# A change to a kernel

A Trainium2 kernel in raw Bass. Each change is traced through the code before it is run; then its result is given, and at the end why.

## The inputs

From the reference program:

~~~python
kernel_name = 'mk_recurrent_d2_jaxref_r8_d9c046'
~~~

The reference program's inputs, by name, type and shape:

~~~text
L0_attn_x: float32 [4, 1024, 128]
L0_attn_Wq: float32 [128, 128]
L0_attn_bq: float32 [128]
L0_attn_Wk: float32 [128, 128]
L0_attn_bk: float32 [128]
L0_attn_Wv: float32 [128, 128]
L0_attn_bv: float32 [128]
L0_attn_Wo: float32 [128, 128]
L0_attn_bo: float32 [128]
L0_attn_rel_table: float32 [255, 8]
L0_ffn_gate_w: float32 [128, 8]
L0_ffn_gate_b: float32 [8]
L0_ffn_expert_w: float32 [8, 128, 128]
L0_ffn_expert_b: float32 [8, 128]
L1_attn_Wq: float32 [128, 128]
L1_attn_Wk: float32 [128, 128]
L1_attn_Wv: float32 [128, 128]
L1_attn_Wo: float32 [128, 128]
L1_attn_lq1: float32 [8]
L1_attn_lk1: float32 [8]
L1_attn_lq2: float32 [8]
L1_attn_lk2: float32 [8]
L1_ffn_router_w: float32 [8, 128]
L1_ffn_w1: float32 [8, 256, 128]
L1_ffn_b1: float32 [8, 256]
L1_ffn_w2: float32 [8, 128, 256]
L1_ffn_b2: float32 [8, 128]
~~~

## The kernel

This version passes the check below. Parts that the changes do not touch are left out, as marked.

~~~python
import concourse.bass as bass
from concourse import mybir
from collections import namedtuple
from contextlib import ExitStack
import numpy as np
F32 = mybir.dt.float32
BF16 = mybir.dt.bfloat16
ALU = mybir.AluOpType
ACT = mybir.ActivationFunctionType
AX = mybir.AxisListType
P = 128
B, S, D = 4, 1024, 128
T = B * S
GROUP = 512
GT = GROUP // P
GROUPS = T // GROUP
H = 16
DH = 8
PAIRS = H // 2
NB = S // P
SLOTS = 6
QPART = [0, 0, 0, 1, 2, 1]
KPART = [1, 2, 0, 0, 0, 1]
QRUNS = [(0, 0, 3, 1), (1, 3, 2, 2), (2, 4, 1, 1)]
KRUNS = [(0, 2, 3, 1), (1, 0, 2, 5), (2, 1, 1, 1)]
ROWS = SLOTS * DH
HALF = P // 2
# ... lines 28 to 34 left out
E = 8
FF = 256
LAMBDA_INIT = 0.8 - 0.6 * float(np.exp(-0.3 * 6))
EPS = 1e-5
# ... lines 39 to 41 left out
CLAMP = 1e18
# ... lines 43 to 47 left out
def position_table_rows(rel):
# ... lines 49 to 51 left out
    for a in range(2):
        rows = rel[np.clip(HALF * a + MAXLEN - 1 - v - late, 0, 2 * MAXLEN - 2)].T
        out[HALF * a:HALF * a + ROWS] = np.tile(rows, (SLOTS, 1))
# ... lines 55 to 78 left out
        for k, step in enumerate(steps):
# ... lines 80 to 124 left out
        if it.kind in ("max", "maxt", "near", "mb", "exp"):
# ... lines 126 to 132 left out
        elif it.kind in ("nsub", "nexp"):
# ... lines 134 to 136 left out
        elif it.kind in ("mrow", "oback", "oturn"):
# ... lines 138 to 159 left out
def build(nc, ins, out):
    ctx = ExitStack()
    with ctx:
        def sb(name, shape, dt=F32):
            return ctx.enter_context(nc.sbuf_tensor(name, shape, dt))
        def sem(name):
            return ctx.enter_context(nc.semaphore(name))
        def dram(name, shape, dt=F32):
            return nc.dram_tensor(name, shape, dt, kind="Internal").ap()
        bank = ctx.enter_context(nc.psum_tensor("bank", [P, 8, 512], F32))
        eye = sb("eye", [P, P])
# ... lines 171 to 175 left out
        col = sb("col", [P, 5])
        bk2 = sb("bk2", [P, 2])
# ... lines 178 to 186 left out
        for layer in range(2):
            w["o", layer] = sb(f"wo{layer}", [P, P])
        gate_w = [sb("gate_w0", [P, E]), sb("gate_w1", [P, E])]
        out_b = [sb("out_b0", [E, P]), sb("out_b1", [E, P])]
        KS = sb("KS", [P, 2, 2, PAIRS, S], BF16)
        QS = sb("QS", [P, QR, PAIRS, 2, P], BF16)
        QN = sb("QN", [KD, NR, PAIRS, HALF, 2, 2], BF16)
        QP = sb("QP", [KD, NR, HALF, H, 2], BF16)
        VV = sb("VV", [P, 2, NB, 168])
# ... lines 196 to 202 stand in the diff
        setup_done = sem("setup_done")
        lam_exp = sem("lam_exp")
        lam_sum = sem("lam_sum")
        setup = ctx.enter_context(ExitStack())
        def setup_sb(name, shape, dt=F32):
            return setup.enter_context(nc.sbuf_tensor(name, shape, dt))
        mask_f = setup_sb("mask_f", [P, 2, P])
# ... lines 210 to 221 left out
        with nc.Block() as block:
            @block.sync
            def _(sp):
                for dst, src in loads:
                    sp.dma_start(dst, src).then_inc(weights_in, 16)
# ... lines 227 to 241 left out
            def _(dve):
# ... lines 243 to 259 left out
                dve.tensor_reduce(lam_s[:, 0:2], lam_w[:, :, :], AX.X, ALU.add).then_inc(lam_sum, 1)
# ... lines 261 to 263 left out
                dve.tensor_scalar(lam_s[:, 3:4], lam_s[:, 2:3], -LAMBDA_INIT, None, ALU.add).then_inc(setup_done, 1)
# ... lines 265 to 270 left out
        def rsqrt(eng, y, v, t, fused):
            i32 = mybir.dt.int32
            eng.tensor_scalar(y.bitcast(i32), v.bitcast(i32), -0.5, float(0x5F3759DF), ALU.mult, ALU.add)
            for _ in range(3):
                eng.drain()
                if fused:
                    eng.scalar_tensor_tensor(t, y, -0.5, y, ALU.mult, ALU.mult)
                    eng.drain()
                    eng.tensor_tensor(t, t, v, ALU.mult)
                    eng.drain()
                    eng.scalar_tensor_tensor(y, t, 1.5, y, ALU.add, ALU.mult)
                else:
                    eng.tensor_tensor(t, y, y, ALU.mult)
                    eng.drain()
                    eng.tensor_tensor(t, t, v, ALU.mult)
                    eng.drain()
                    eng.tensor_scalar(t, t, -0.5, 1.5, ALU.mult, ALU.add)
                    eng.drain()
                    eng.tensor_tensor(y, y, t, ALU.mult)
            eng.drain()
        def token_stage(layer, x_src, stage):
# ... lines 292 to 297 stand in the diff
            X = local("X", [P, GT, P])
            stats = local("stats", [P, GT, 6])
# ... lines 300 to 306 stand in the diff
            PARTS = local("PARTS", [P, 3, 3, GROUP], BF16)
            VA = local("VA", [P, GT, HV, VD + 1])
            LG = local("LG", [P, GT, E])
            L2 = local("L2", [P, GT, E])
            SEL = local("SEL", [P, GT, E])
            OH = local("OH", [P, 2, GT, E])
            MX = local("MX", [P, 4, GT])
            C = local("C", [P, 2, GT, E])
# ... lines 315 to 323 stand in the diff
            proj_psum, proj_used = sem(n + "proj_psum"), sem(n + "proj_used")
            f_ready, p1_ready, r_ready, p2_ready = (sem(n + s) for s in ("f_ready", "p1_ready", "r_ready", "p2_ready"))
            parts_ready, v_ready, qk_stored, v_stored = (sem(n + s) for s in ("parts_ready", "v_ready", "qk_stored", "v_stored"))
            logits_psum, c_ready, ct_psum, ct_ready, bias_psum, bias_used = (
                sem(n + s) for s in ("logits_psum", "c_ready", "ct_psum", "ct_ready", "bias_psum", "bias_used"))
# ... lines 329 to 334 stand in the diff
                w[name, layer] = local(f"w{name}", [P, P])
            if layer == 0:
                exp_w = local("exp_w", [P, E, P])
                expert_loads = [(exp_w[:, :, :], ins["expert_w"])]
            else:
                w1 = local("w1", [P, E, FF])
# ... lines 341 to 371 stand in the diff
                                           ALU.subtract).then_inc(r_ready, 1)
# ... lines 373 to 383 stand in the diff
                    def store_v(f):
                        sp.wait_ge(v_ready, f + 1)
                        sp.dma_start(v_v[f], VA[:, :, :, :].rearrange("p t h d -> p t (h d)")).then_inc(v_stored, 16)
# ... lines 387 to 398 stand in the diff
                    for name in "qkv":
                        sp.dma_start(w[name, layer][:, :], ins[f"W{name}{layer}"]).then_inc(proj_in, 16)
                    for to, src in expert_loads:
                        sp.dma_start(to, src).then_inc(expert_in, 16)
                    sp.wait_ge(v_ones, 1)
                    for c in range(2):
                        store_v(c)
                        store_qk(0, c)
                    with sp.Fori(1, B) as b:
                        for c in range(2):
                            store_v(2 * b + c)
                            store_gate(2 * b + c - 2)
                            store_qk(b, c)
# ... lines 412 to 418 stand in the diff
                    if layer == 0:
                        act.wait_ge(setup_done, 2)
                    def body(kind, f, p, k):
                        if kind == "expert" and layer == 1:
                            if k == 0 and type(f) is int and f == 0:
# ... lines 424 to 468 stand in the diff
                    if layer == 0:
                        pe.wait_ge(weights_in, LOADED)
                        pe.wait_ge(setup_done, 2)
                    pe.wait_ge(proj_in, 48)
                    def tile(p, t):
                        return XT[:, p, t * P:(t + 1) * P]
# ... lines 475 to 543 stand in the diff
                    def spread(a):
                        return a[:, :, None].broadcast_to([P, GT, E])
                    def pick(scores, best, one_hot):
                        dve.tensor_reduce(best, scores, AX.X, ALU.max)
                        dve.drain()
                        dve.tensor_tensor(SEL[:, :, :], scores, spread(best), ALU.is_equal)
                        dve.drain()
                        dve.tensor_tensor(SEL[:, :, :], SEL[:, :, :], rank[:, :, :], ALU.mult)
                        dve.drain()
                        dve.tensor_reduce(MX[:, 3, :], SEL[:, :, :], AX.X, ALU.max)
# ... lines 554 to 560 stand in the diff
                        dve.drain()
# ... lines 562 to 587 stand in the diff
                                                         bv[:, :].rearrange("p (h d) -> p h d", d=DH), ALU.add)
                        else:
                            last = dve.tensor_copy(VA[:, :, :, 0:2 * DH], vp)
                        last.then_inc(proj_used, 1)
                        dve.drain()
                        dve.sem_inc(v_ready, 1)
                    def route(f, p):
                        dve.wait_ge(logits_psum, f + 1)
                        lp = bank[:, SMALL, 0:GT * E].rearrange("p (t e) -> p t e", e=E)
                        if layer == 0:
                            for t in range(GT):
                                dve.tensor_tensor(LG[:, t, :], lp[:, t], gate_b[:, :], ALU.add)
                        else:
                            dve.tensor_copy(LG[:, :, :], lp)
                        dve.drain()
                        pick(LG[:, :, :], MX[:, 0, :], OH[:, 0, :, :])
                        if layer == 0:
                            dve.tensor_copy(C[:, p, :, :], OH[:, 0, :, :]).then_inc(c_ready, 1)
                        else:
                            dve.scalar_tensor_tensor(L2[:, :, :], OH[:, 0, :, :], -BIG, LG[:, :, :], ALU.mult, ALU.add)
                            dve.drain()
                            pick(L2[:, :, :], MX[:, 1, :], OH[:, 1, :, :])
                            dve.tensor_tensor(MX[:, 2, :], MX[:, 1, :], MX[:, 0, :], ALU.subtract).then_inc(diff_ready, 1)
                    def router_weights(f, p):
                        dve.wait_ge(lean_ready, f + 1)
                        dve.tensor_scalar(MX[:, 1, :], lean[:, :], -0.5, 0.5, ALU.mult, ALU.add)
                        dve.tensor_scalar(MX[:, 2, :], lean[:, :], 0.5, 0.5, ALU.mult, ALU.add)
                        dve.drain()
                        dve.tensor_tensor(LG[:, :, :], OH[:, 0, :, :], spread(MX[:, 1, :]), ALU.mult)
                        dve.tensor_tensor(L2[:, :, :], OH[:, 1, :, :], spread(MX[:, 2, :]), ALU.mult)
# ... lines 618 to 624 stand in the diff
                            dve.wait_ge(y_psum, f * E + k + 1)
                            for t in range(GT):
                                last = dve.scalar_tensor_tensor(ACC[:, p, t, :], bank[:, YB + k % 2, t * P:(t + 1) * P],
                                                                C[:, p, t, k:k + 1], ACC[:, p, t, :], ALU.mult, ALU.add)
                            last.then_inc(y_used, 1)
                            if k == E - 1:
                                dve.drain()
                                dve.sem_inc(acc_ready, 1)
                        if kind == "gate" and layer == 1:
                            dve.wait_ge(ge_ready, f + 1)
# ... lines 635 to 646 stand in the diff
        def attention_stage(layer, x_src, dst, stage):
            plan = attention_plan(layer)
            n = f"a{layer}_"
            def local(name, shape, dt=F32):
                return stage.enter_context(nc.sbuf_tensor(f"{n}{name}", shape, dt))
            EX = local("EX", [P, ER, H, P])
# ... lines 653 to 675 left out
            kv_in = [sem(n + f"kv_in{i}") for i in range(2)]
            q_in = [sem(n + f"q_in{i}") for i in range(QR)]
            m_in = [sem(n + f"m_in{i}") for i in range(QR)]
            max_psum, max_used = sem(n + "max_psum"), sem(n + "max_used")
            perm_done, pm_ready = sem(n + "perm_done"), sem(n + "pm_ready")
            m_ready, m_psum, m_split = sem(n + "m_ready"), sem(n + "m_psum"), sem(n + "m_split")
            act_psum, act_done, av_done = sem(n + "act_psum"), sem(n + "act_done"), sem(n + "av_done")
            nsub_done, nexp_done, av_last = sem(n + "nsub_done"), sem(n + "nexp_done"), sem(n + "av_last")
            o_copied, ob_psum, o_normed, ot_psum, ot_ready, s_psum = (
                sem(n + s) for s in ("o_copied", "ob_psum", "o_normed", "ot_psum", "ot_ready", "s_psum"))
            misc_used = sem(n + "misc_used")
            on_ready = sem(n + "on_ready")
            xg_in = [sem(n + f"xg_in{i}") for i in range(2)]
            final_done = sem(n + "final_done")
            stored = [sem(n + f"stored{i}") for i in range(2)]
# ... lines 691 to 694 left out
            x_v = x_src.rearrange("(u p) d -> u p d", p=P)
# ... lines 696 to 717 left out
            def near_scores(pe, it):
                r = it.u % NR
                for b in range(2):
                    out_b = bank[:, 2 * it.n + b, :].rearrange("p (q c) -> p q c", c=2 * H)
# ... lines 722 to 731 left out
            def far_scores(pe, it, rows):
                masked = layer == 1 and block_of(it.u) == it.jb
                for k in range(4):
                    for hh in range(2):
                        pair = 4 * it.part + k
# ... lines 737 to 739 left out
                if masked:
                    for hh in range(2):
                        last = pe.matmul(bank[:, 2 * it.n + hh, :].rearrange("p (h i) -> p h i", h=4), eye_b[:, :],
                                         mask_b[:, 1:2, :].broadcast_to([P, 4, P]), start=False, stop=True,
                                         skip_group_check=True)
                return last
            def row_scores(pe, it):
# ... lines 747 to 753 left out
                if seg == 0:
                    for hh in range(2):
                        last = pe.matmul(bank[:, 2 * it.n + hh, :].rearrange("p (h j) -> p h j", h=4), eye_b[:, :],
                                         mask_b[:, 0:1, :].broadcast_to([P, 4, P]), start=False, stop=True,
                                         skip_group_check=True)
                return last
            with nc.Block() as block:
                @block.sync
                def _(sp):
                    def load_q(u):
                        r, i0 = u % QR, block_of(u) * P
# ... lines 765 to 776 stand in the diff
                    load_q(0)
                    load_kv(0)
                    for u in range(1, QR):
                        load_q(u)
                    load_kv(1)
                    for it in plan:
                        u = it.u
                        if it.kind == "msplit":
                            sp.wait_ge(m_split, u + 1)
# ... lines 786 to 790 left out
                        if it.kind == "ocopy":
                            sp.wait_ge(o_copied, u + 1)
# ... lines 793 to 796 left out
                        if it.kind == "final":
                            sp.wait_ge(final_done, u + 1)
# ... lines 799 to 801 left out
                            else:
                                natural = dst.rearrange("(u a i) d -> u i a d", a=2, i=HALF)[row_of(u)]
                                sp.dma_start(natural, XO[:, u % 2, :]).then_inc(stored[u % 2], 16)
                    for r in range(2):
                        sp.wait_ge(stored[r], 16 * UNITS // 2)
                @block.gpsimd
                def _(pool):
                    def load_xg(u):
                        if u >= 2:
                            pool.wait_ge(final_done, u - 1)
                        pool.sem_inc(waited, 1)
                        pool.dma_start(XG[:, u % 2, 0, :], x_v[row_of(u)]).then_inc(xg_in[u % 2], 16)
# ... lines 814 to 860 left out
                def _(act):
                    for it in plan:
                        kind, u, jb, part = it.kind, it.u, it.jb, it.part
                        if kind in ("near", "mb", "exp"):
                            act.wait_ge(act_psum, it.k + 1)
                            src = slot_banks(it)
                            by_head = src.rearrange("p hh (k i) -> p hh k i", k=4)
                        if kind == "near":
                            act.activation(near_buffer(u, jb)[:, part, :], src.rearrange("p b c -> p (b c)"), ACT.Copy).then_inc(act_done, 1)
                        elif kind == "mb":
                            act.activation(as_banks(MB, part), by_head, ACT.Copy).then_inc(act_done, 1)
                        elif kind == "exp":
                            if part == 0 and it.need >= ER:
                                act.wait_ge(av_done, it.need - ER + 1)
                            act.activation(as_banks(EX[:, it.need % ER], part), by_head, ACT.Exp, scale=SCALE).then_inc(act_done, 1)
                        elif kind == "nexp":
                            act.wait_ge(nsub_done, it.need + 1)
                            sn = near_buffer(u, jb)[:, part, :]
                            act.activation(sn, sn, ACT.Exp, scale=SCALE).then_inc(nexp_done, 1)
                        elif kind == "ocopy":
                            act.wait_ge(av_last, u + 1)
                            act.activation(OS[:, :], bank[:, AV, :], ACT.Copy).then_inc(o_copied, 1)
                        elif kind == "oturned":
                            act.wait_ge(ot_psum, u + 1)
                            act.activation(OT[:, :], bank[:, MISC, 0:P], ACT.Copy).then_inc(ot_ready, 1)
                @block.tensor
                def _(pe):
# ... lines 888 to 892 left out
                    for it in plan:
                        kind, u, jb, part = it.kind, it.u, it.jb, it.part
# ... lines 895 to 897 left out
                        if kind == "near" and it.first or kind == "max" and layer == 1:
                            if u % NB == 0:
                                pe.wait_ge(kv_in[u // NB % 2], KVD * (u // NB // 2 + 1))
# ... lines 901 to 916 left out
                        elif kind == "mrow":
# ... lines 918 to 920 left out
                            pe.transpose(bank[0:H, MISC, 0:P], M[:, u % 2, :], eye[:, :]).then_inc(m_psum, 1)
# ... lines 922 to 933 left out
                        elif kind == "av":
# ... lines 935 to 951 left out
                            if not near(u, jb):
                                if it.last:
                                    pe.wait_ge(av_last, u + 1)
                                    pe.sem_inc(av_done, 1)
# ... lines 956 to 964 left out
                        elif kind == "oturn":
# ... lines 966 to 968 left out
                            pe.transpose(bank[:, MISC, 0:P], OF[:, :], eye[:, :]).then_inc(ot_psum, 1)
# ... lines 970 to 977 left out
                def _(dve):
                    for it in plan:
                        kind, u, jb, part = it.kind, it.u, it.jb, it.part
# ... lines 981 to 983 left out
                        if kind == "max" and layer == 0:
                            pm = as_banks(PM, part)
                            dve.tensor_tensor(pm, mb.rearrange("p hh (k i) -> p hh k i", k=4), pm, ALU.max).then_inc(max_used, 1)
                            if part == 1:
                                dve.drain()
                                if it.last:
                                    dve.sem_inc(pm_ready, 1)
# ... lines 991 to 998 left out
                        elif kind == "maxt":
                            dve.tensor_reduce(M[:, u % 2, :].rearrange("p (hh k) -> p k hh", hh=2)[:, 4 * part:4 * part + 4, :],
                                              mb.rearrange("p b (k hh j) -> p (b k) hh j", k=2, hh=2), AX.X, ALU.max).then_inc(max_used, 1)
# ... lines 1002 to 1059 left out
        for layer, (src, dst) in enumerate(((xf, x_mid), (x_mid, out))):
# ... lines 1061 to 1064 left out
def kernel(L0_attn_x, L0_attn_Wq, L0_attn_bq, L0_attn_Wk, L0_attn_bk, L0_attn_Wv, L0_attn_bv, L0_attn_Wo, L0_attn_bo,
# ... lines 1066 to 1101 left out
    ins = {k[3:]: nc.dram_tensor(k, v.shape, mybir.dt.from_np(v.dtype), kind="ExternalInput").ap()
# ... lines 1103 to 1107 left out
~~~

## The check

Each version is built for the chip and then run in the instruction-level simulator with its race detector on. The run must end, and the outputs must be finite and agree with the reference within bounds. A version can fail by a data race, a semaphore race, a deadlock, NaN or inf, wrong values, a read of memory that it has not written, or a refusal by the build. The simulator fills memory that was never written with NaN and refuses most reads of bytes that still belong to an earlier tile. The race detector takes semaphore waits and drains, with what follows from them, as order. Queue order serves between TensorE's matmuls and transposes, except in the row-tile case below; on another engine it does not order a compute instruction's write after an earlier compute instruction's read, whatever the distance. It also counts as data races, when nothing orders them, two engines on one PSUM bank and 32-partition quadrant, reads included; two matmuls from different row tiles of one tiling mode into one bank and quadrant; and two Pool instructions in which different Q7 cores both read or both write the same 16 partitions, the cores being counted from each operand's start partition. A wait on an engine's compute instruction covers its earlier compute instructions. Most reads of SBUF or PSUM bytes last written under another tensor's name are refused, padding included.

## Change 1, to the kernel above

~~~diff
--- before.py
+++ after.py
@@ -196,7 +196,8 @@
         newton = sb("newton", [P, 8])
         x_mid = dram("x_mid", (T, D))
         g_dram = dram("g_dram", (T, D))
-        qk_dram = dram("qk_dram", (3, B, 2, SLOTS, DH, PAIRS, S), BF16)
+        q_dram = dram("q_dram", (B, 2, SLOTS, DH, PAIRS, S), BF16)
+        k_dram = dram("k_dram", (2, B, SLOTS, 2, DH, PAIRS, S), BF16)
         v_dram = [dram("v_dram0", (T, H * (DH + 1))), dram("v_dram1", (T, PAIRS * (2 * DH + 1)))]
         weights_in = sem("weights_in")
         waited = sem("waited")
@@ -292,6 +293,7 @@
             n = f"t{layer}_"
             streams = 3 if layer == 0 else 2
             HV, VD = (H, DH) if layer == 0 else (PAIRS, 2 * DH)
+            QKS = 96 + 48 * (streams - 1)
             v_ones = sem(n + "v_ones")
             def local(name, shape, dt=F32):
                 return stage.enter_context(nc.sbuf_tensor(f"{n}{name}", shape, dt))
@@ -300,7 +302,7 @@
             mv = local("mv", [P, GT, 2])
             var = local("var", [P, GT])
             rstd = local("rstd", [P, GT])
-            XN = local("XN", [P, GT, P])
+            XN = local("XN", [P, 2, GT, P])
             XT = local("XT", [P, 2, GROUP])
             FQ = local("FQ", [P, 3, GROUP])
             FR = local("FR", [P, 3, GROUP])
@@ -315,9 +317,13 @@
             lean = local("lean", [P, GT])
             CT = local("CT", [E, GROUP])
             HM = local("HM", [P, 2, 2, GROUP])
-            ACC = local("ACC", [P, 2, GT, P])
-            GE = local("GE", [P, GT, P])
-            HA = local("HA", [P, GT, P])
+            if layer == 0:
+                CTB = local("CTB", [E, GROUP], BF16)
+                pick_e = local("pick_e", [E, E, P], BF16)
+            else:
+                ACC = local("ACC", [P, 2, GT, P])
+                GE = local("GE", [P, GT, P])
+                HA = local("HA", [P, GT, P])
             G = local("G", [P, GT, P])
             x_in, x_free = sem(n + "x_in"), sem(n + "x_free")
             xn_ready, xt_psum, xt_ready = sem(n + "xn_ready"), sem(n + "xt_psum"), sem(n + "xt_ready")
@@ -329,6 +335,8 @@
             diff_ready, lean_ready = sem(n + "diff_ready"), sem(n + "lean_ready")
             hid_psum, hid_ready = sem(n + "hid_psum"), sem(n + "hid_ready")
             y_psum, y_used = sem(n + "y_psum"), sem(n + "y_used")
+            var_ready, rstd_ready = sem(n + "var_ready"), sem(n + "rstd_ready")
+            cb_psum, cb_used, xm_ready = sem(n + "cb_psum"), sem(n + "cb_used"), sem(n + "xm_ready")
             acc_ready, ge_ready, g_ready, g_stored = (sem(n + s) for s in ("acc_ready", "ge_ready", "g_ready", "g_stored"))
             expert_in, proj_in = sem(n + "expert_in"), sem(n + "proj_in")
             for name in "qkv":
@@ -341,31 +349,44 @@
                 b1 = local("b1", [P, E, 2])
                 w2 = local("w2", [P, E, 2, P])
                 expert_loads = [(w1[:, :, :], ins["w1"]), (b1[:, :, :], ins["b1"]), (w2[:, :, :, :], ins["w2"])]
-            SMALL, QB, KB, VB, HB, YB = 0, 1, 2, 3, 4, 6
+            SMALL, PROJ, HB, YB = 0, 1, 2, 6
             x_v = x_src.rearrange("(g t p) d -> g p t d", t=GT, p=P)
             g_v = g_dram.rearrange("(g t p) d -> g p t d", t=GT, p=P)
             v_v = v_dram[layer].rearrange("(g t p) d -> g p t d", t=GT, p=P)
-            def steps(body, g, p, experts=True, front=True, gate=True):
+            def steps(body, g, p, experts=True, front=True, norm=True, gate=True):
                 for e in range(E):
                     if experts:
                         body("expert", g, p, e)
+                    if e == 1 and norm:
+                        body("stats", g + 2, p, None)
                     if e == 4 and gate:
                         body("gate", g - 1, 1 - p, None)
                     if front:
                         body("front", g + 1, 1 - p, e)
+                    if e == 6 and norm:
+                        body("norm", g + 2, p, None)
             def run(eng, body):
+                body("stats", 0, 0, None)
+                body("norm", 0, 0, None)
                 steps(body, -1, 1, experts=False, gate=False)
                 steps(body, 0, 0, gate=False)
-                with eng.Fori(0, GROUPS // 2 - 1) as pair:
+                with eng.Fori(0, GROUPS // 2 - 2) as pair:
                     steps(body, 2 * pair + 1, 1)
                     steps(body, 2 * pair + 2, 0)
-                steps(body, GROUPS - 1, 1, front=False)
+                steps(body, GROUPS - 3, 1)
+                steps(body, GROUPS - 2, 0, norm=False)
+                steps(body, GROUPS - 1, 1, front=False, norm=False)
                 body("gate", GROUPS - 1, 1, None)
             with nc.Block() as block:
                 @block.gpsimd
                 def _(pool):
                     pool.dma_start(X[:, :, :], x_v[0]).then_inc(x_in, 16)
                     pool.memset(VA[:, :, :, VD:VD + 1], 1.0).then_inc(v_ones, 1)
+                    def scale(f):
+                        pool.wait_ge(var_ready, f + 1)
+                        pool.sem_inc(waited, 1)
+                        rsqrt(pool, rstd[:, :], var[:, :], newton[:, 0:GT], fused=False)
+                        pool.sem_inc(rstd_ready, 1)
                     def parts(f):
                         pool.wait_ge(p1_ready, f + 1)
                         pool.tensor_tensor(FR[:, 0:streams, :], FQ[:, 0:streams, :], PARTS[:, 0, 0:streams, :],
@@ -373,11 +394,18 @@
                         pool.wait_ge(p2_ready, f + 1)
                         pool.tensor_tensor(PARTS[:, 2, 0:streams, :], FR[:, 0:streams, :], PARTS[:, 1, 0:streams, :],
                                            ALU.subtract).then_inc(parts_ready, 1)
-                    with pool.Fori(0, GROUPS - 1) as f:
-                        pool.wait_ge(x_free, f + 1)
+                    def load_x(f):
+                        pool.wait_ge(x_free, f)
                         pool.sem_inc(waited, 1)
-                        pool.dma_start(X[:, :, :], x_v[f + 1]).then_inc(x_in, 16)
+                        pool.dma_start(X[:, :, :], x_v[f]).then_inc(x_in, 16)
+                    scale(0)
+                    load_x(1)
+                    scale(1)
+                    with pool.Fori(0, GROUPS - 2) as f:
+                        load_x(f + 2)
                         parts(f)
+                        scale(f + 2)
+                    parts(GROUPS - 2)
                     parts(GROUPS - 1)
                 @block.sync
                 def _(sp):
@@ -387,12 +415,17 @@
                     def store_qk(b, c):
                         f, span = 2 * b + c, slice(c * GROUP, (c + 1) * GROUP)
                         sp.wait_ge(parts_ready, f + 1)
-                        for s in range(streams):
-                            for part, s0, ns, step in (QRUNS if s == 0 else KRUNS):
-                                for hh in range(2):
-                                    half = PARTS[hh * HALF:(hh + 1) * HALF, part, s, :]
-                                    sp.dma_start(qk_dram[s][b][hh, s0:s0 + step * (ns - 1) + 1:step, :, :, span].rearrange("s d p t -> (d p) s t"),
-                                                 half[:, None, :].broadcast_to([HALF, ns, GROUP])).then_inc(qk_stored, 16)
+                        for part, s0, ns, step in QRUNS:
+                            slots = slice(s0, s0 + step * (ns - 1) + 1, step)
+                            for hh in range(2):
+                                sp.dma_start(q_dram[b][hh, slots, :, :, span].rearrange("s d p t -> (d p) s t"),
+                                             PARTS[hh * HALF:(hh + 1) * HALF, part, 0, None, :].broadcast_to([HALF, ns, GROUP]))\
+                                  .then_inc(qk_stored, 16)
+                        for v in range(streams - 1):
+                            for part, s0, ns, step in KRUNS:
+                                slots = slice(s0, s0 + step * (ns - 1) + 1, step)
+                                sp.dma_start(k_dram[v][b][slots, :, :, :, span].rearrange("s h d p t -> (h d p) s t"),
+                                             PARTS[:, part, v + 1, None, :].broadcast_to([P, ns, GROUP])).then_inc(qk_stored, 16)
                     def store_gate(f):
                         sp.wait_ge(g_ready, f + 1)
                         sp.dma_start(g_v[f], G[:, :, :]).then_inc(g_stored, 16)
@@ -412,7 +445,7 @@
                     store_gate(GROUPS - 2)
                     store_gate(GROUPS - 1)
                     sp.wait_ge(v_stored, 16 * GROUPS + 1)
-                    sp.wait_ge(qk_stored, 96 * streams * GROUPS + 1)
+                    sp.wait_ge(qk_stored, QKS * GROUPS + 1)
                     sp.wait_ge(g_stored, 16 * GROUPS + 1)
                 @block.scalar
                 def _(act):
@@ -424,45 +457,52 @@
                                 act.wait_ge(expert_in, 16 * len(expert_loads))
                             for h in range(2):
                                 act.wait_ge(hid_psum, f * 2 * E + 2 * k + h + 1)
-                                act.activation(HM[:, k % 2, h, :], bank[:, HB + h, :], ACT.Gelu,
+                                act.activation(HM[:, k % 2, h, :], bank[:, HB + 2 * (k % 2) + h, :], ACT.Gelu,
                                                bias=b1[:, k, h:h + 1]).then_inc(hid_ready, 1)
                         if kind == "gate":
-                            act.wait_ge(acc_ready, f + 1)
                             if layer == 0:
+                                act.wait_ge(y_psum, f * E + E)
                                 act.wait_ge(g_stored, 16 * f + 1)
-                                act.activation(G[:, :, :], ACC[:, p, :, :], ACT.Silu).then_inc(g_ready, 1)
+                                act.activation(G[:, :, :].rearrange("p t d -> p (t d)"), bank[:, YB + p, :], ACT.Silu).then_inc(y_used, 1)
+                                act.drain()
+                                act.sem_inc(g_ready, 1)
                             else:
+                                act.wait_ge(acc_ready, f + 1)
                                 act.activation(GE[:, :, :], ACC[:, p, :, :], ACT.Tanh, scale=0.5)
                                 act.activation(HA[:, :, :], ACC[:, p, :, :], ACT.Copy, scale=0.5).then_inc(ge_ready, 1)
-                        if kind == "front" and k == 1:
+                        if kind == "front" and k == 0:
                             act.wait_ge(xt_psum, f + 1)
                             act.activation(XT[:, p, :], bank[:, SMALL, :], ACT.Copy).then_inc(xt_ready, 1)
+                        if kind == "front" and k == 1 and layer == 0:
+                            act.wait_ge(proj_psum, 3 * f + 1)
+                            act.activation(FQ[:, 0, :], bank[:, PROJ, :], ACT.Identity, bias=col[:, 0:1]).then_inc(proj_used, 1)
                         if kind == "front" and k == 2 and layer == 0:
-                            for st in range(streams):
-                                act.wait_ge(proj_psum, 3 * f + min(st, 1) + 1)
-                                bias = col[:, 0:1] if st == 0 else bk2[:, st - 1:st]
-                                last = act.activation(FQ[:, st, :], bank[:, QB + min(st, 1), :], ACT.Identity, bias=bias)
-                                if st == 0:
-                                    last.then_inc(proj_used, 1)
+                            act.wait_ge(proj_psum, 3 * f + 2)
+                            for st in range(1, streams):
+                                last = act.activation(FQ[:, st, :], bank[:, PROJ, :], ACT.Identity, bias=bk2[:, st - 1:st])
                             last.then_inc(proj_used, 1)
                             act.drain()
                             act.sem_inc(f_ready, 1)
                         if kind == "front" and k == 3:
-                            act.wait_ge(qk_stored, f * 96 * streams + 1)
+                            act.wait_ge(qk_stored, f * QKS + 1)
                             act.wait_ge(f_ready, f + 1)
                             act.activation(PARTS[:, 0, 0:streams, :], FQ[:, 0:streams, :], ACT.Copy).then_inc(p1_ready, 1)
                         if kind == "front" and k == 4 and layer == 1:
                             act.wait_ge(diff_ready, f + 1)
                             act.activation(lean[:, :], MX[:, 2, :], ACT.Tanh, scale=0.5).then_inc(lean_ready, 1)
-                        if kind == "front" and k == 6:
+                        if kind == "front" and k == 5:
                             act.wait_ge(ct_psum, f + 1)
-                            act.activation(CT[:, :], bank[0:E, SMALL, :], ACT.Copy).then_inc(ct_ready, 1)
+                            last = act.activation(CT[:, :], bank[0:E, SMALL, :], ACT.Copy)
+                            if layer == 0:
+                                last = act.activation(CTB[:, :], bank[0:E, SMALL, :], ACT.Copy)
+                            last.then_inc(ct_ready, 1)
+                        if kind == "front" and k == 6 and layer == 1:
+                            act.wait_ge(bias_psum, f + 1)
+                            act.activation(ACC[:, p, :, :].rearrange("p t d -> p (t d)"), bank[:, SMALL, :], ACT.Copy)\
+                               .then_inc(bias_used, 1)
                         if kind == "front" and k == 7:
                             act.wait_ge(r_ready, f + 1)
                             act.activation(PARTS[:, 1, 0:streams, :], FR[:, 0:streams, :], ACT.Copy).then_inc(p2_ready, 1)
-                            act.wait_ge(bias_psum, f + 1)
-                            act.activation(ACC[:, p, :, :].rearrange("p t d -> p (t d)"), bank[:, SMALL, :], ACT.Copy)\
-                               .then_inc(bias_used, 1)
                     run(act, body)
                 @block.tensor
                 def _(pe):
@@ -475,69 +515,95 @@
                     def hidden(g, p, e):
                         for h in range(2):
                             pe.wait_ge(hid_ready, g * 2 * E + 2 * e + h + 1)
-                            pe.matmul(bank[:, HB + h, :], w1[:, e, h * P:(h + 1) * P], XT[:, p, :],
+                            pe.matmul(bank[:, HB + 2 * (e % 2) + h, :], w1[:, e, h * P:(h + 1) * P], XT[:, p, :],
                                       start=True, stop=True).then_inc(hid_psum, 1)
+                    def spread_choice(g, e):
+                        pe.wait_ge(cb_used, g * (E // 2) + e // 2 + 1)
+                        for k in range(2):
+                            last = pe.matmul(bank[:, HB + e % 4 + k, :], pick_e[:, e + k, :], CTB[:, :], start=True, stop=True)
+                        last.then_inc(cb_psum, 1)
                     def body(kind, f, p, k):
-                        if kind == "expert":
+                        if kind == "expert" and layer == 0:
                             if k == 0 and type(f) is int and f == 0:
                                 pe.wait_ge(expert_in, 16 * len(expert_loads))
-                            if layer == 1:
-                                if k == 0 and type(f) is int and f == 0:
-                                    hidden(0, 0, 0)
-                                if k + 1 < E:
-                                    hidden(f, p, k + 1)
-                                elif not (type(f) is int and f == GROUPS - 1):
-                                    hidden(f + 1, 1 - p, 0)
-                                pe.wait_ge(hid_ready, f * 2 * E + 2 * k + 2 + 2)
+                            if k % 2 == 0:
+                                if k + 2 < E:
+                                    spread_choice(f, k + 2)
+                                pe.wait_ge(xm_ready, f * (E // 2) + k // 2 + 1)
+                            for t in range(GT):
+                                last = pe.matmul(bank[:, YB + p, t * P:(t + 1) * P], HM[:, k // 2 % 2, k % 2, t * P:(t + 1) * P],
+                                                 exp_w[:, k, :], start=False, stop=k == E - 1, skip_group_check=True)
+                            last.then_inc(y_psum, 1)
+                        if kind == "expert" and layer == 1:
+                            if k == 0 and type(f) is int and f == 0:
+                                pe.wait_ge(expert_in, 16 * len(expert_loads))
+                                hidden(0, 0, 0)
+                            if k + 1 < E:
+                                hidden(f, p, k + 1)
+                            elif not (type(f) is int and f == GROUPS - 1):
+                                hidden(f + 1, 1 - p, 0)
+                            pe.wait_ge(hid_ready, f * 2 * E + 2 * k + 2 + 4)
                             pe.wait_ge(y_used, f * E + k + 1)
                             for t in range(GT):
                                 y = bank[:, YB + k % 2, t * P:(t + 1) * P]
-                                if layer == 0:
-                                    last = pe.matmul(y, tile(p, t), exp_w[:, k, :], start=True, stop=True)
-                                else:
-                                    for h in range(2):
-                                        last = pe.matmul(y, HM[:, k % 2, h, t * P:(t + 1) * P], w2[:, k, h, :],
-                                                         start=h == 0, stop=h == 1)
+                                for h in range(2):
+                                    last = pe.matmul(y, HM[:, k % 2, h, t * P:(t + 1) * P], w2[:, k, h, :],
+                                                     start=h == 0, stop=h == 1)
                             last.then_inc(y_psum, 1)
-                        if kind == "front" and k == 1:
-                            pe.wait_ge(bias_used, f + 1)
+                        if kind == "front" and k == 0:
+                            pe.wait_ge(bias_used if layer == 1 else ct_ready, f + 1)
                             pe.wait_ge(xn_ready, f + 1)
                             for t in range(GT):
-                                last = pe.transpose(bank[:, SMALL, t * P:(t + 1) * P], XN[:, t, :], eye[:, :])
+                                last = pe.transpose(bank[:, SMALL, t * P:(t + 1) * P], XN[:, p, t, :], eye[:, :])
                             last.then_inc(xt_psum, 1)
-                        if kind == "front" and k == 2:
+                        if kind == "front" and k == 1:
                             pe.wait_ge(xt_ready, f + 1)
-                            pe.wait_ge(proj_used, 3 * f + 3)
-                            pe.matmul(bank[:, QB, :], w["q", layer][:, :], XT[:, p, :], start=True, stop=True)\
+                            pe.wait_ge(proj_used, 3 * f + 1)
+                            pe.matmul(bank[:, PROJ, :], w["q", layer][:, :], XT[:, p, :], start=True, stop=True)\
                               .then_inc(proj_psum, 1)
-                            pe.matmul(bank[:, KB, :], w["k", layer][:, :], XT[:, p, :], start=True, stop=True)\
-                              .then_inc(proj_psum, 1)
-                            for t in range(GT):
-                                last = pe.matmul(bank[:, VB, t * P:(t + 1) * P], tile(p, t), w["v", layer][:, :],
-                                                 start=True, stop=True)
-                            last.then_inc(proj_psum, 1)
                             for t in range(GT):
                                 last = pe.matmul(bank[:, SMALL, t * E:(t + 1) * E], tile(p, t), gate_w[layer][:, :],
                                                  start=True, stop=True)
                             last.then_inc(logits_psum, 1)
-                        if kind == "front" and k == 6:
+                        if kind == "front" and k == 2:
+                            pe.wait_ge(proj_used, 3 * f + 2)
+                            pe.matmul(bank[:, PROJ, :], w["k", layer][:, :], XT[:, p, :], start=True, stop=True)\
+                              .then_inc(proj_psum, 1)
+                        if kind == "front" and k == 3:
+                            pe.wait_ge(proj_used, 3 * f + 3)
+                            for t in range(GT):
+                                last = pe.matmul(bank[:, PROJ, t * P:(t + 1) * P], tile(p, t), w["v", layer][:, :],
+                                                 start=True, stop=True)
+                            last.then_inc(proj_psum, 1)
+                        if kind == "front" and k == 5:
                             pe.wait_ge(c_ready, f + 1)
                             for t in range(GT):
                                 last = pe.transpose(bank[0:E, SMALL, t * P:(t + 1) * P], C[:, p, t, :], eye[:, :])
                             last.then_inc(ct_psum, 1)
-                        if kind == "front" and k == 7:
-                            pe.wait_ge(ct_ready, f + 1)
+                        if kind == "front" and k == 6:
+                            pe.wait_ge(ct_ready, f + 1 + (layer == 0))
+                            if layer == 0:
+                                pe.wait_ge(y_used, f + 1)
                             for t in range(GT):
-                                last = pe.matmul(bank[:, SMALL, t * P:(t + 1) * P], CT[:, t * P:(t + 1) * P],
-                                                 out_b[layer][:, :], start=True, stop=True)
+                                last = pe.matmul(bank[:, SMALL if layer else YB + p, t * P:(t + 1) * P], CT[:, t * P:(t + 1) * P],
+                                                 out_b[layer][:, :], start=layer == 1 or t == 0, stop=layer == 1,
+                                                 skip_group_check=layer == 0)
                             last.then_inc(bias_psum, 1)
+                        if kind == "front" and k == 7 and layer == 0:
+                            spread_choice(f, 0)
                     run(pe, body)
                 @block.vector
                 def _(dve):
-                    dve.sem_inc(bias_used, 1)
-                    dve.sem_inc(proj_used, 3)
+                    dve.sem_inc(proj_used, 1)
                     dve.sem_inc(y_used, 2)
-                    dve.sem_inc(hid_ready, 2)
+                    if layer == 0:
+                        dve.sem_inc(ct_ready, 1)
+                        dve.sem_inc(cb_used, 2)
+                        dve.tensor_copy(pick_e[:, :, :], eye[0:E, 0:E, None].broadcast_to([E, E, P]))
+                        dve.drain()
+                    else:
+                        dve.sem_inc(bias_used, 1)
+                        dve.sem_inc(hid_ready, 4)
                     dve.sem_inc(qk_stored, 1)
                     dve.sem_inc(v_stored, 1)
                     dve.sem_inc(g_stored, 1)
@@ -554,7 +620,7 @@
                         dve.drain()
                         dve.tensor_tensor(one_hot, SEL[:, :, :], spread(MX[:, 3, :]), ALU.is_equal)
                         dve.drain()
-                    def normalise(f):
+                    def statistics(f):
                         dve.wait_ge(x_in, 16 * f + 16)
                         for t in range(GT):
                             dve.bn_stats(stats[:, t, :], X[:, t, :])
@@ -562,26 +628,26 @@
                         for t in range(GT):
                             dve.bn_aggr(mv[:, t, :], stats[:, t, :])
                         dve.drain()
-                        dve.tensor_scalar(var[:, :], mv[:, :, 1], EPS, None, ALU.add)
-                        dve.drain()
-                        rsqrt(dve, rstd[:, :], var[:, :], newton[:, 0:GT], fused=True)
+                        dve.tensor_scalar(var[:, :], mv[:, :, 1], EPS, None, ALU.add).then_inc(var_ready, 1)
+                    def normalise(f, p):
+                        dve.wait_ge(rstd_ready, f + 1)
                         for t in range(GT):
-                            last = dve.tensor_scalar(XN[:, t, :], X[:, t, :], mv[:, t, 0:1], rstd[:, t:t + 1],
+                            last = dve.tensor_scalar(XN[:, p, t, :], X[:, t, :], mv[:, t, 0:1], rstd[:, t:t + 1],
                                                      ALU.subtract, ALU.mult)
                         last.then_inc(xn_ready, 1)
                         dve.drain()
                         dve.sem_inc(x_free, 1)
-                    def take_projections(f):
-                        if layer == 1:
-                            for s in range(streams):
-                                dve.wait_ge(proj_psum, 3 * f + s + 1)
-                                dve.tensor_scalar(FQ[:, s, :], bank[:, QB + s, :], CLAMP, -CLAMP, ALU.min, ALU.max)\
-                                   .then_inc(proj_used, 1)
+                    def take_part(f, st):
+                        dve.wait_ge(proj_psum, 3 * f + st + 1)
+                        dve.tensor_scalar(FQ[:, st, :], bank[:, PROJ, :], CLAMP, -CLAMP, ALU.min, ALU.max)\
+                           .then_inc(proj_used, 1)
+                        if st == 1:
                             dve.drain()
                             dve.sem_inc(f_ready, 1)
+                    def take_values(f):
                         dve.wait_ge(proj_psum, 3 * f + 3)
                         dve.wait_ge(v_stored, 16 * f + 1)
-                        vp = bank[:, VB, :].rearrange("p (t h d) -> p t h d", t=GT, d=DH * (1 + layer))
+                        vp = bank[:, PROJ, :].rearrange("p (t h d) -> p t h d", t=GT, d=DH * (1 + layer))
                         if layer == 0:
                             for t in range(GT):
                                 last = dve.tensor_tensor(VA[:, t, :, 0:DH], vp[:, t],
@@ -618,7 +684,15 @@
                         dve.drain()
                         dve.tensor_tensor(C[:, p, :, :], LG[:, :, :], L2[:, :, :], ALU.add).then_inc(c_ready, 1)
                     def body(kind, f, p, k):
-                        if kind == "expert":
+                        if kind == "expert" and layer == 0 and k % 2 == 0:
+                            dve.wait_ge(cb_psum, f * (E // 2) + k // 2 + 1)
+                            if not (type(f) is int and f == 0 and k < 4):
+                                dve.wait_ge(y_psum, f * E + k - 2)
+                            dve.tensor_tensor(HM[:, k // 2 % 2, :, :], bank[:, HB + k % 4:HB + k % 4 + 2, :],
+                                              XT[:, p:p + 1, :].broadcast_to([P, 2, GROUP]), ALU.mult).then_inc(cb_used, 1)
+                            dve.drain()
+                            dve.sem_inc(xm_ready, 1)
+                        if kind == "expert" and layer == 1:
                             dve.drain()
                             if k == 0:
                                 dve.wait_ge(bias_used, f + 2)
@@ -635,12 +709,16 @@
                             dve.wait_ge(g_stored, 16 * f + 1)
                             dve.scalar_tensor_tensor(G[:, :, :], GE[:, :, :], 1.0, HA[:, :, :], ALU.add, ALU.mult)\
                                .then_inc(g_ready, 1)
-                        if kind == "front" and k == 0:
-                            normalise(f)
+                        if kind == "stats":
+                            statistics(f)
+                        if kind == "norm":
+                            normalise(f, p)
+                        if kind == "front" and k in (1, 2) and layer == 1:
+                            take_part(f, k - 1)
                         if kind == "front" and k == 2:
-                            take_projections(f)
+                            route(f, p)
                         if kind == "front" and k == 3:
-                            route(f, p)
+                            take_values(f)
                         if kind == "front" and k == 4 and layer == 1:
                             router_weights(f, p)
                     run(dve, body)
@@ -765,12 +843,12 @@
                         for half in range(2):
                             for hh in range(2):
                                 if layer == 0 or hh == half:
-                                    src = qk_dram[0][u // NB][hh].rearrange("s d p t -> (s d) p t")
+                                    src = q_dram[u // NB][hh].rearrange("s d p t -> (s d) p t")
                                     sp.dma_start(QS[half * HALF:half * HALF + ROWS, r, :, hh, :], src[:, :, i0:i0 + P]).then_inc(q_in[r], 16)
                     def load_kv(b):
                         for v in range(2 - layer):
                             for hh in range(2):
-                                src = qk_dram[1 + v][b][hh].rearrange("s d p t -> (s d) (p t)")
+                                src = k_dram[v][b][:, hh].rearrange("s d p t -> s d (p t)")
                                 sp.dma_start(KS[hh * HALF:hh * HALF + ROWS, b % 2, v, :, :].rearrange("r p t -> r (p t)"), src)\
                                   .then_inc(kv_in[b % 2], 16)
                         sp.dma_start(VV[:, b % 2, :, 0:VH * (VD + 1)], v_v[b]).then_inc(kv_in[b % 2], 16)
~~~

### Trace

**1. The diff in order.**
- `qk_dram` becomes `q_dram` and `k_dram` (slot dim ahead of half), with `QKS` = 192 in layer 0 and 144 in layer 1.
- `XN` gets two slots. Layer 0 drops `ACC`, `GE`, `HA` and gains `CTB`, `pick_e`.
- New semaphores are `var_ready`, `rstd_ready`, `cb_psum`, `cb_used`, `xm_ready`.
- Banks are SMALL 0, PROJ 1 (shared by q, k, v), HB 2-5, YB 6-7.
- `steps`/`run` gain "stats" and "norm", two groups ahead. The dynamic loop has two trips.
- Pool takes over `rsqrt`. The sync engine stores q per half and k over 128 partitions.
- ACT, PE and DVE bodies are re-phased. Layer 0 experts use a choice-scaled x and accumulate in PSUM.
- `load_q` and `load_kv` read the new DRAM tensors.

**2. Loop coverage.** GROUPS = 8. The static steps -1 and 0, `Fori(0, 2)` for groups 1-4, then 5, 6, 7 have parities 1,0,1,0,1,0,1,0,1. Stats/norm cover 0 (prologue), 1 (step -1), up to 7 (step 5). Steps 6 and 7 have `norm=False`. Pool gives `scale` 0, 1, 2..7, `load_x` 1, 2..7, `parts` 0..5, 6, 7. All counts agree.

**3. X, var, rstd.** `load_x(f)` waits `x_free >= f`, incremented after the drain in `normalise(f-1)`. `statistics(f)` waits `16f+16`. Can stats(f+1) overwrite `mv` or `var` too early? `mv` is drained after norm(f). Pool's read of `var` precedes `rstd_ready`, which norm(f) awaited. Pool rewrites `rstd` only after `var_ready` f+2, behind that same drain. `rsqrt` ends in a drain before `rstd_ready`, and both operands are SBUF, legal for Pool.

**4. XN.** norm(2) writes slot 0 at step 0, e=6, and PE read slot 0 in front(0). DVE has by then waited `logits_psum` 2 in `route(1)`, a PE increment later than those transposes. A middle trip, norm(5) against front(3), has the same chain.

**5. Could Pool's in-order list deadlock?** In trip f, `load_x(f+2)` needs norm(f+1), step f-1. `parts(f)` needs ACT k=3 and k=7 of step f-1, and `scale(f+2)` needs stats in step f, e=1. ACT at step 0, k=7 waits `r_ready` 2, hence `load_x(3)`, hence norm(2) at DVE step 0, e=6. That norm needs `scale(2)`, behind only `parts(0)`, whose p2 came in step -1, once `load_x(2)` has its norm(1), also of step -1. PE up to expert 6 needs nothing from ACT's k=7, so the chain ends. The last trip f=5 loads x 7 after norm(6).

**6. PROJ.** `proj_used` starts at 1. q waits 3f+1, its reader makes 3f+2, k waits that, its reader makes 3f+3, v waits that, and `take_values` makes 3f+4, the next q's target. `proj_psum` readers wait 3f+1, 3f+2, 3f+3. These hold in both layers (ACT or `take_part`). FQ reuse: xt_ready for f+1 comes from ACT after its k=7 wait on `r_ready`, so Pool and ACT reads of FQ precede any new write.

**7. SMALL.** The x transposes are read by ACT before logits (`xt_ready`). Logits are read before the C transposes (`c_ready`). In layer 0, `ct_ready` starts at 1, k=6 waits f+2, and the next k=0 waits (f+1)+1, the same value: both `CT` and `CTB` copies are finished. Layer 1 keeps `bias_used` f+1.

**8. Choice spreading.** `pick_e[j,k,:]` is delta(j,k), so the bf16 matmul gives C_k(t) on all partitions; one-hot values are exact. Is `pick_e` written before PE reads it? `cb_used` is raised before the copy, so it does not prove that. The earlier `c_ready` wait at k=5 does: it is a DVE increment after the copy and drain. Pairs e=0,2,4,6 use banks 2-3, 4-5, 2-3, 4-5. Waits for g=0 are 1,2,3,4 against initial 2, so e=4 needs pair 0 read. For g=1, e=0 the wait is 5, meaning pair 2 of g=0.

**9. HM and XT in layer 0.** DVE at k waits `y_psum` f·8+k-2. k=4 needs experts 0,1 of the slot; the next group's k=0 needs 0..5 and k=2 all eight. The multiply has one PSUM input only. It is drained before `xm_ready`, which PE awaits at each even k. CTB's last read for g is in expert 4, before the C transposes at front k=5 whose `ct_psum` lets ACT rewrite it. XT[p] is rewritten after `xn_ready` f+3, a DVE increment following expert 6's multiply.

**10. PSUM accumulation.** Does `start` only at t=0 lose a column block? The Trainium skill, on PSUM, says `first_mm` clears bits over the whole bank in the written quadrants and later matmuls overwrite where bits are clear. Bias t=1..3 therefore overwrite, and the eight expert matmuls add. No other group starts in YB+p meanwhile. Bias needs `y_used` f+1: for f=2 that is 3, after gate(0) of step 1, e=4; bias(2) is e=6. The K=8 bias and K=128 expert matmuls are separated by `cb_psum` and `xm_ready`.

**11. Layer 1 hidden.** `hid_ready` starts at 4. hidden(g,e,h) waits 16g+2e+h+1, which is gelu(e-2,h) on the same bank. The y matmul waits 16g+2k+6, both halves of k. HM[k%2] is safe: `hid_psum` for k follows y(k-2). ACC rewritten at k=6 follows gate reads at e=4 through `ct_ready` to `bias_psum`.

**12. Gate and stores.** gate(f) waits `y_psum` 8f+8 and `g_stored` 16f+1. `g_ready` follows a drain. In sync order, store_gate(f-1) sits behind store_v(f+1), ready in step f, so ACT in step f+1 can proceed. Store counts are 3·2·16=96 for q and 3·16=48 per k stream, equal to `QKS`. PARTS partition is h·64+d·8+p, and (h d p) has uniform stride S in `k_dram`, so the merge is legal.

**13. load_kv.** Source is [6, 8, 8192], because s and d no longer merge; destination is [48, 8192]. Is it the same data? Elements are equal in number, row r = 8s+d, and the destination's partitions stay in dim 0. No printed line forbids unequal ranks. Increments per load are unchanged.

**14. DVE scratch.** `route` now precedes `take_values`. LG, OH and MX reuse is separated by drains in `pick`, `take_values`, `router_weights` and the layer 1 expert branch. `lean` reuse is ordered through `diff_ready`.

**15. Space.** Layer 0 falls by 8192-5120 = 3072 bytes per partition and layer 1 grows by 2048. The total cannot be formed from printed lines.

**16. Weighing.** No race, miscount or cycle was found. The riskiest new access is the start=False accumulation into YB+p, closed by `start=layer == 1 or t == 0` with the `y_used` f+1 wait. Residual doubt lies in the unequal ranks of `load_kv` and in unseen space. The forecast is a pass.

Verdict before the run: it passes the check (chance of passing: 80 in 100).

### Result

The version passed the check. It also gave the right result on a Trainium2 chip.

## Why change 1 passed

A near version deadlocked:

~~~text
DeadlockException: Deadlock detected!
simulate(): machine quiescent with 11 timeline(s) still parked — deadlock:
  Core 0: PE waits for ACT, ACT waits for PL, PL waits for DVE, DVE waits for PE.
  The program has branches, so an instruction said to be still to come may never run.
  Core 0: PE is stuck at I-28374 (EventSemaphore, just before kernel.py:549): t1_hid_ready (Sem205) is 4 and must be >= 6. ACT I-27960 (Activation, kernel.py:459) would add 1, but comes 3 instructions after I-27957, where ACT is stuck; 95 more instructions would add to it.
[cut]
~~~

From that version to this one:

~~~diff
--- before.py
+++ after.py
@@ -385,4 +385,5 @@
                     def scale(f):
                         pool.wait_ge(var_ready, f + 1)
+                        pool.sem_inc(waited, 1)
                         rsqrt(pool, rstd[:, :], var[:, :], newton[:, 0:GT], fused=False)
                         pool.sem_inc(rstd_ready, 1)
@@ -403,6 +404,6 @@
                     with pool.Fori(0, GROUPS - 2) as f:
                         load_x(f + 2)
+                        parts(f)
                         scale(f + 2)
-                        parts(f)
                     parts(GROUPS - 2)
                     parts(GROUPS - 1)
~~~

The place most easily broken was Pool's in-order list. In the near version `scale(f + 2)` stood before `parts(f)`, so in trip 0 Pool waited for `var_ready` 3 before it could raise `r_ready` to 1. `var_ready` 3 comes from stats of group 2, which DVE reaches in step 0 after experts 0 and 1.

In layer 1 those experts need `y_psum`. PE's expert 0 waits `hid_ready` for 0 + 0 + 2 + 4 = 6. The message shows `t1_hid_ready` at 4, its starting count, with no Gelu done. The Gelu that would add 1, I-27960, lies behind ACT's I-27957. That is the front k = 7 wait on `r_ready` 1 of step -1: the message has ACT waiting for Pool, `r_ready` is the only semaphore raised by Pool that ACT's body awaits, and this is its last such wait before the first Gelu. This gives the printed ring PE, ACT, PL, DVE.

Here `parts(f)` comes first. It needs `load_x(2)`, which waits for `x_free` 2 from norm(1) in step -1, and the ACT copies of step -1. ACT then passes to the Gelus, and stats(2) becomes reachable. Layer 0's experts 0 and 1 of step 0 need only ACT results from before that k = 7 wait (`XT`, `CT`, `CTB`), which fits the `t1_` prefix.

The rule comes from code and message: one engine's wait holds back everything behind it. The pass and the chip result are both reported for this version.

The trace in hindsight. Step 5 decided it: it follows the in-order Pool list and puts `scale(2)` "behind only `parts(0)`, whose p2 came in step -1", the order that the near version reverses. It does not spell out that layer 1's Gelus of step 0 lie behind ACT's k = 7 of step -1. Its chain for step 0 recounts correctly: `r_ready` 2, `load_x(3)`, `x_free` 3, norm(2). The counts for `proj_used`, `cb_used`, `hid_ready` and `QKS` (192 and 144) also hold. Step 13 left builder acceptance of the unequal ranks open, and step 15 left the space total open; the build and run settle both for this version.

To carry over. When work moves to an in-order engine and is prefetched groups ahead, follow each wait in the first trip, per layer, and check that it needs nothing produced behind a later item on that same list.
